# A change to a kernel

A Trainium2 kernel in Tile for eight cores. Each change is traced through the code before it is run; then its result is given, and at the end why.

## The inputs

From the reference program:

~~~python
kernel_name = 'mk_xattn_ffn_d2_seqx_r8_c8fb27'
~~~

The reference program's inputs, by name, type and shape, before any split over the cores:

~~~text
x: bfloat16 [64, 128, 128]
ctx_1024: bfloat16 [64, 120, 128]
L0_xattn_Wq: bfloat16 [128, 128]
L0_xattn_bq: bfloat16 [128]
L0_xattn_Wkv: bfloat16 [128, 256]
L0_xattn_bkv: bfloat16 [256]
L0_xattn_Wproj: bfloat16 [128, 128]
L0_xattn_bproj: bfloat16 [128]
L0_xattn_gq: bfloat16 [8]
L0_xattn_gk: bfloat16 [8]
L0_ffn_w1: bfloat16 [512, 128]
L0_ffn_conv_w: bfloat16 [512, 1, 3]
L0_ffn_conv_b: bfloat16 [512]
L0_ffn_w2: bfloat16 [128, 512]
L1_xattn_w1_w: bfloat16 [128, 128]
L1_xattn_w1_b: bfloat16 [128]
L1_xattn_w2_w: bfloat16 [128, 256]
L1_xattn_w2_b: bfloat16 [128]
L1_ffn_gate_w: bfloat16 [128, 8]
L1_ffn_Wg: bfloat16 [8, 128, 256]
L1_ffn_Wu: bfloat16 [8, 128, 256]
L1_ffn_Wd: bfloat16 [8, 256, 128]
~~~

## The kernel

This version passes the check below.

~~~python
import numpy as np
import concourse.bass as bass
import concourse.tile as tile
from concourse import mybir
ACT = mybir.ActivationFunctionType
ALU = mybir.AluOpType
AX = mybir.AxisListType
F32 = mybir.dt.float32
BF16 = mybir.dt.bfloat16
I32 = mybir.dt.int32
D = 128
SC = 120
BL = 8
NB = 4
NG = BL // NB
H = 16
HD = 8
HID = 512
E = 8
I2 = 256
MAGIC = 12582912.0
NPE = (4, 8)
SCORE_BOUND = 60.0
def input_shard_spec():
    sh = ("core_a", "core_b", "hbm")
    return {"x": (sh, None, None), "ctx_1024": (sh, None, None)}
def kernel(tc, ins, outs):
    nc = tc.nc
    out = outs[0]
    V, A, P, T = nc.vector, nc.scalar, nc.gpsimd, nc.tensor
    with (
        tc.sbuf_pool(name="const", bufs=1) as cp,
        tc.sbuf_pool(name="work0", bufs=2) as wp0,
        tc.sbuf_pool(name="work1", bufs=2) as wp1,
        tc.psum_pool(name="pmm0", bufs=2) as pmm0,
        tc.psum_pool(name="pmm1", bufs=2) as pmm1,
    ):
        wps, pmms = (wp0, wp1), (pmm0, pmm1)
        last = {}
        def after(inst, *names):
            for n in names:
                if n in last:
                    tc.add_manual_dep(inst.ins, last[n].ins.name, mybir.DependencyInfo(
                        mybir.DependencyClass.NoSync, mybir.DependencyReason.DATA), reason="table order")
            return inst
        def mm(g):
            return pmms[g].tile([128, 512], F32, name=f"mm{g}", tag="mm")
        def mmb(g):
            return pmms[g].tile([128, 1024], BF16, name=f"mmb{g}", tag="mm")
        def bc(ap, shape):
            return ap.broadcast_to(shape)
        nc.scalar.preload_act_table_set("natural_log_exp_and_others")
        ident = cp.tile([128, 128], BF16, name="ident")
        V.memset(ident[:], 1.0)
        P.affine_select(out=ident[:], in_=ident[:], compare_op=ALU.is_equal, fill=0.0,
                        base=0, pattern=[[-1, 128]], channel_multiplier=1)
        xin = cp.tile([128, BL, D], BF16, name="xin")
        xr = ins["x"].rearrange("b s d -> s b d")
        ctx = cp.tile([SC, BL, D], BF16, name="ctx")
        cr = ins["ctx_1024"].rearrange("b s d -> s b d")
        wkv = cp.tile([D, 2 * D], BF16, name="wkv")
        wq = cp.tile([D, D], BF16, name="wq")
        grow = cp.tile([1, 2, HD], BF16, name="grow")
        for i, nm in enumerate(("L0_xattn_gq", "L0_xattn_gk")):
            (nc.sync if i else nc.scalar).dma_start(out=grow[:, i, :], in_=ins[nm][:].unsqueeze(0))
        nc.sync.dma_start(out=xin[:, 0:NB, :], in_=xr[:, 0:NB, :])
        nc.scalar.dma_start(out=wkv[:], in_=ins["L0_xattn_Wkv"][:, :])
        nc.scalar.dma_start(out=ctx[:, 0:NB, :], in_=cr[:, 0:NB, :])
        nc.sync.dma_start(out=wq[:], in_=ins["L0_xattn_Wq"][:, :])
        brow = cp.tile([128, 5 * 512], BF16, name="brow")
        zrow = cp.tile([128, 512], BF16, name="zrow")
        V.memset(zrow[:], 0.0)
        V.memset(brow[:, 0:1536], 0.0)
        onesk = cp.tile([128, 128], BF16, name="onesk")
        V.memset(onesk[:], 0.0)
        V.memset(onesk[0:1, :], 1.0)
        V.memset(brow[:, 1536:2560], 0.0)
        def row(src, n, off, rep):
            nc.gpsimd.dma_start(
                out=brow[0:1, off:off + rep * n].rearrange("p (r n) -> p r n", r=rep),
                in_=src[:].unsqueeze(0).unsqueeze(0).broadcast_to([1, rep, n]),
            )
        row(ins["L0_xattn_bkv"], 256, 512, 2)
        row(ins["L0_xattn_bq"], 128, 0, 4)
        gqk = cp.tile([D, 2], BF16, name="gqk")
        for i, nm in enumerate(("L0_xattn_gq", "L0_xattn_gk")):
            nc.gpsimd.dma_start(
                out=gqk[:, i:i + 1],
                in_=ins[nm][:].unsqueeze(0).broadcast_to([H, HD]).unsqueeze(2),
            )
        hmask = cp.tile([128, 4], F32, name="hmask")
        msrc = np.zeros((128, 4), np.float32)
        for p in range(128):
            msrc[p, (p // HD) % 4] = 1.0
        nc.sync.dma_start(out=hmask[:], in_=nc.inline_tensor(msrc, name="hmask_src")[:, :])
        nc.sync.dma_start(out=xin[:, NB:, :], in_=xr[:, NB:, :])
        nc.scalar.dma_start(out=ctx[:, NB:, :], in_=cr[:, NB:, :])
        row(ins["L0_xattn_bproj"], 128, 1024, 4)
        row(ins["L0_ffn_conv_b"], 512, 1536, 1)
        row(ins["L1_xattn_w2_b"], 128, 2048, 4)
        bq4, bkv2, bproj4, convb, w2b4 = (brow[:, i * 512:(i + 1) * 512] for i in range(5))
        w1 = cp.tile([128, 4, D], BF16, name="w1")
        nc.sync.dma_start(out=w1[:], in_=ins["L0_ffn_w1"].rearrange("(c h) d -> h c d", h=128))
        wproj = cp.tile([D, D], BF16, name="wproj")
        nc.sync.dma_start(out=wproj[:], in_=ins["L0_xattn_Wproj"][:, :])
        w2 = cp.tile([128, HID], BF16, name="w2")
        nc.sync.dma_start(out=w2[:], in_=ins["L0_ffn_w2"][:, :])
        cw = cp.tile([128, 4, 3], BF16, name="cw")
        nc.sync.dma_start(out=cw[:], in_=ins["L0_ffn_conv_w"].rearrange("(c h) o k -> h c (o k)", h=128))
        l1w1 = cp.tile([D, D], BF16, name="l1w1")
        nc.sync.dma_start(out=l1w1[:], in_=ins["L1_xattn_w1_w"][:, :])
        l1b1 = cp.tile([D, 1], BF16, name="l1b1")
        nc.gpsimd.dma_start(out=l1b1[:], in_=ins["L1_xattn_w1_b"][:].unsqueeze(1))
        l1w2 = cp.tile([D, 2 * D], BF16, name="l1w2")
        nc.sync.dma_start(out=l1w2[:], in_=ins["L1_xattn_w2_w"][:, :])
        gw = cp.tile([D, E], BF16, name="gw")
        nc.sync.dma_start(out=gw[:], in_=ins["L1_ffn_gate_w"][:, :])
        selsrc = np.zeros((128, 4, 128), np.float32)
        for t in range(128):
            for k in range(2):
                selsrc[t, (t % 2) * 2 + k, 64 * k + t // 2] = 1.0
        sel32 = cp.tile([128, 4, 128], F32, name="sel32")
        nc.sync.dma_start(out=sel32[:], in_=nc.inline_tensor(selsrc.reshape(128, 512), name="sel_src")[:, :]
                          .rearrange("p (a b) -> p a b", a=4))
        wg = cp.tile([D, E, I2], BF16, name="wg")
        nc.sync.dma_start(out=wg[:], in_=ins["L1_ffn_Wg"].rearrange("e d i -> d e i"))
        wu = cp.tile([D, E, I2], BF16, name="wu")
        nc.sync.dma_start(out=wu[:], in_=ins["L1_ffn_Wu"].rearrange("e d i -> d e i"))
        wd = cp.tile([128, E, 2, D], BF16, name="wd")
        nc.sync.dma_start(out=wd[:], in_=ins["L1_ffn_Wd"].rearrange("e (c i) d -> i e c d", i=128))
        onesf = cp.tile([128, 128], F32, name="onesf")
        P.memset(onesf[:], 1.0)
        gvec = cp.tile([D, 1], F32, name="gvec")
        P.tensor_scalar(gvec[:], gqk[:, 0:1], float(1.0 / np.sqrt(HD)), None, op0=ALU.mult)
        P.tensor_tensor(out=gvec[:], in0=gvec[:], in1=gqk[:, 1:2], op=ALU.mult)
        vaug = cp.tile([SC, BL, H, HD + 1], BF16, name="vaug")
        P.memset(vaug[:, :, :, HD:HD + 1], 1.0)
        xqT = cp.tile([128, BL, 130], BF16, name="xqT")
        P.memset(xqT[:, :, 0:130:129], 0.0)
        sel = cp.tile([128, 4, 128], BF16, name="sel")
        esel = cp.tile([128, E, 128], BF16, name="esel")
        P.memset(esel[:], 1.0)
        P.affine_select(out=esel[:], in_=esel[:], compare_op=ALU.is_equal, fill=0.0,
                        base=0, pattern=[[-1, E], [0, 128]], channel_multiplier=1)
        gprod = cp.tile([1, HD], F32, name="gprod")
        V.scalar_tensor_tensor(out=gprod[:], in0=grow[:, 0, :], scalar=float(np.sqrt(HD)), in1=grow[:, 1, :],
                               op0=ALU.mult, op1=ALU.mult)
        bound = cp.tile([1, 1], F32, name="bound")
        V.tensor_reduce(out=bound[:], in_=gprod[:], axis=AX.X, op=ALU.max, apply_absolute_value=True)
        warm = mm(1)
        for _ in range(9):
            T.matmul(warm[:], lhsT=zrow[:, 0:128], rhs=zrow[:], start=True, stop=True)
        bound_reg = nc.values_load(bound[:].bitcast(I32))
        mhalf = cp.tile([128, NB], F32, name="mhalf")
        P.memset(mhalf[:], -0.5)
        magic = cp.tile([128, 1], F32, name="magic")
        V.memset(magic[:], MAGIC)
        epsc = cp.tile([128, 2], F32, name="epsc")
        V.memset(epsc[:, 0:1], 1e-5)
        V.memset(epsc[:, 1:2], 1e-6)
        def rsqrt_act(g, dst, src, ei, scale, n):
            p = dst.shape[0]
            t = wps[g].tile([128, 64], F32, name="rs_l", bufs=2)[:p, 0:n]
            A.activation(out=t, in_=src, func=ACT.Ln, bias=epsc[:p, ei:ei + 1], scale=scale)
            return A.activation(out=dst, in_=t, func=ACT.Exp, scale=-0.5)
        def ln_stats(g, xs, act=False):
            st = wps[g].tile([128, NB, 6], F32, name="ln_st")
            mv = wps[g].tile([128, NB, 2], F32, name="ln_mv")
            rstd = wps[g].tile([128, NB], F32, name="ln_rstd")
            for b in range(NB):
                V.bn_stats(out=st[:, b, :], in_=xs[:, b, :])
            for b in range(NB):
                V.bn_aggr(out=mv[:, b, :], in_=st[:, b, :])
            if act:
                rsqrt_act(g, rstd[:], mv[:, :, 1], 0, 1.0, NB)
            else:
                P.tensor_scalar(rstd[:], mv[:, :, 1], 1e-5, None, op0=ALU.add)
                P.tensor_tensor(out=rstd[:], in0=rstd[:], in1=mhalf[:], op=ALU.pow)
            return mv, rstd
        def ln_transposed(g, xs, name, first=False):
            mv, rstd = ln_stats(g, xs, first)
            xn = wps[g].tile([128, NB, D], BF16, name="xn", bufs=1)
            for b in range(NB):
                (P if b == NB - 1 and not first else V).tensor_scalar(xn[:, b, :], xs[:, b, :], mv[:, b, 0:1], rstd[:, b:b + 1],
                                                        op0=ALU.subtract, op1=ALU.mult)
            xnT = wps[g].tile([128, NB * 128], BF16, name=name, bufs=1)
            ps = mmb(g)
            for b in range(NB):
                T.transpose(ps[:, b * 128:(b + 1) * 128], xn[:, b, :], ident[:])
            cpy = (V.tensor_copy if first and g else A.copy)(out=xnT[:], in_=ps[:, 0:NB * 128])
            if first and g == 0:
                last["xnT"] = cpy
            return xnT
        ctxT = cp.tile([128, BL, SC], BF16, name="ctxT")
        KT = cp.tile([128, BL, SC], BF16, name="KT")
        kk = cp.tile([128, BL, SC], BF16, name="kk")
        cb = cp.tile([128, BL, SC], BF16, name="cb")
        P.memset(cb[:], 0.0)
        gTs = [cp.tile([128, NB * 128], BF16, name=f"gT{g}") for g in range(NG)]
        for gt in gTs:
            P.memset(gt[:], 0.0)
        cv = cp.tile([SC, BL, D], BF16, name="cv")
        def fl(t, g):
            return t[:, g * NB:(g + 1) * NB, :].rearrange("p b s -> p (b s)")
        def context(g):
            bs = range(g * NB, (g + 1) * NB)
            if g == 0:
                pt = psc[0].tile([128, 2, 1024], BF16, name="pt", tag="sc")
                pkk = psc[0].tile([128, 2, 512], F32, name="pkk", tag="sc")
            ps = pt[:, 0] if g == 0 else mmb(g)
            for i, b in enumerate(bs):
                T.transpose(ps[:, i * SC:(i + 1) * SC], ctx[:, b, :], ident[:SC, :SC])
            last["ctxT"] = A.copy(out=fl(ctxT, g), in_=ps[:, 0:NB * SC])
            khat = wps[g].tile([SC, NB, D], BF16, name="khat", bufs=1)
            ss = wps[g].tile([SC, NB * H], F32, name="kss")
            rk = wps[g].tile([SC, NB * H], F32, name="krk")
            pks = []
            for i0 in range(0, NB, 2):
                pk = pkk[:, i0 // 2] if g == 0 else mm(g)
                T.matmul(pk[:SC, :], lhsT=onesk[:, :SC], rhs=bkv2, start=True, stop=False, skip_group_check=True)
                for i in range(2):
                    T.matmul(pk[:SC, i * 256:(i + 1) * 256], lhsT=ctxT[:, g * NB + i0 + i, :], rhs=wkv[:],
                             start=False, stop=True, skip_group_check=True)
                pkv = pk[:SC, :].rearrange("p (b t h d) -> p b t h d", b=2, t=2, h=H)
                pks.append(pkv)
                sq = wps[g].tile([SC, 2, H, HD], F32, name="ksq")
                A.activation(out=sq[:], in_=pkv[:, :, 0], func=ACT.Square)
                A.copy(out=vaug[:, g * NB + i0:g * NB + i0 + 2, :, 0:HD], in_=pkv[:, :, 1])
                V.tensor_reduce(out=ss[:, i0 * H:(i0 + 2) * H], in_=sq[:].rearrange("p b h d -> p (b h) d"),
                                axis=AX.X, op=ALU.add)
            last["krk"] = rsqrt_act(g, rk[:], ss[:], 1, 1.0 / HD, NB * H)
            for i in range(NB):
                V.tensor_tensor(
                    out=khat[:, i, :].rearrange("p (h d) -> p h d", h=H),
                    in0=pks[i // 2][:, i % 2, 0],
                    in1=bc(rk[:, i * H:(i + 1) * H].unsqueeze(2), [SC, H, HD]), op=ALU.mult)
            ps = pt[:, 1] if g == 0 else mmb(g)
            for i, b in enumerate(bs):
                T.transpose(ps[:, i * SC:(i + 1) * SC], khat[:, i, :], ident[:SC, :SC])
            V.tensor_scalar(fl(KT, g), ps[:, 0:NB * SC], gvec[:, 0:1], None, op0=ALU.mult)
        inv_sqrt_d = float(1.0 / np.sqrt(D))
        def context_l1(g, l1w2T):
            bs = range(g * NB, (g + 1) * NB)
            cT = fl(ctxT, g)
            ps = mm(g)
            T.matmul(ps[:, 0:NB * SC], lhsT=l1w1[:], rhs=cT, start=True, stop=True)
            A.activation(out=fl(kk, g), in_=ps[:, 0:NB * SC], func=ACT.Copy, scale=inv_sqrt_d)
            ps = mm(g)
            T.matmul(ps[0:1, 0:NB * SC], lhsT=l1b1[:], rhs=cT, start=True, stop=True)
            A.activation(out=fl(cb, g)[0:1], in_=ps[0:1, 0:NB * SC], func=ACT.Copy, scale=inv_sqrt_d)
            ps = mm(g)
            for i, b in enumerate(bs):
                T.matmul(ps[:SC, i * 128:(i + 1) * 128], lhsT=ctxT[:, b, :], rhs=l1w2T[:, 1, :], start=True, stop=True)
            A.copy(out=fl(cv, g), in_=ps[:SC, 0:512])
        def prep_scales():
            def absmean(w, n, name):
                rs = cp.tile([128, 1], F32, name=name + "_rs")
                junk = wps[1].tile([128, 512], BF16, name="junk", bufs=1)
                after(A.activation(out=junk[:], in_=w, func=ACT.Abs, accum_out=rs[:]), "xnT" if name == "wm1" else "krk")
                ps = psc[0].tile([128, 2, 512], F32, name="wsum", tag="sc")
                T.matmul(ps[:, 0, 0:1], lhsT=onesf[:], rhs=rs[:], start=True, stop=True)
                m = cp.tile([128, 2], F32, name=name + "_m")
                V.tensor_scalar(m[:, 0:1], ps[:, 0, 0:1], 1.0 / n, 1e-5, op0=ALU.mult, op1=ALU.max)
                V.reciprocal(out=m[:, 1:2], in_=m[:, 0:1])
                return m
            w1f = w1[:].rearrange("p c d -> p (c d)")
            wm1 = absmean(w1f, HID * D, "wm1")
            wm2 = absmean(w2[:], HID * D, "wm2")
            return wm1, wm2
        def prep_ternary(wm1, wm2):
            def ternary(eng, w, m, name):
                t = cp.tile([128, 512], F32, name=name + "t")
                i = cp.tile([128, 512], BF16, name=name + "i")
                eng.tensor_scalar(t[:], w, m[:, 1:2], MAGIC, op0=ALU.mult, op1=ALU.add)
                eng.tensor_scalar(t[:], t[:], MAGIC + 1.0, MAGIC - 1.0, op0=ALU.min, op1=ALU.max)
                eng.tensor_scalar(i[:], t[:], MAGIC, None, op0=ALU.subtract)
                return i
            w1f = w1[:].rearrange("p c d -> p (c d)")
            w1i = ternary(V, w1f, wm1, "w1")
            w1j = cp.tile([128, 3, 512], BF16, name="w1j")
            for j in range(3):
                V.tensor_tensor(out=w1j[:, j, :].rearrange("p (c d) -> p c d", c=4), in0=w1i[:].rearrange("p (c d) -> p c d", c=4),
                                in1=bc(cw[:, :, j:j + 1], [128, 4, 128]), op=ALU.mult)
            w2i = ternary(P, w2[:], wm2, "w2")
            return wm1, wm2, w1j, w2i
        def prep_ffn(wm1, wm2, w1j, w2i):
            w1c = cp.tile([128, 3, 512], BF16, name="w1c")
            w2T = cp.tile([128, 4, 128], BF16, name="w2T")
            for src, dst in ((w1j[:, 0, :], w1c[:, 0, :]), (w1j[:, 1, :], w1c[:, 1, :]), (w1j[:, 2, :], w1c[:, 2, :]),
                             (w2i[:], w2T[:].rearrange("p c d -> p (c d)"))):
                ps = mmb(0)
                for c in range(4):
                    T.transpose(ps[:, c * 128:(c + 1) * 128], src[:, c * 128:(c + 1) * 128], ident[:])
                V.tensor_copy(out=dst, in_=ps[:, 0:512])
            return wm1, wm2, w1c, w2T
        def prep_l1():
            g = 1
            l1w2T = cp.tile([128, 2, 128], BF16, name="l1w2T")
            ps = mmb(g)
            for c in range(2):
                T.transpose(ps[:, c * 128:(c + 1) * 128], l1w2[:, c * 128:(c + 1) * 128], ident[:])
            A.copy(out=l1w2T[:].rearrange("p c d -> p (c d)"), in_=ps[:, 0:256])
            P.tensor_copy(out=sel[:], in_=sel32[:])
            return l1w2T
        def l0_q(g, x0):
            pq = mm(g)
            T.matmul(pq[:], lhsT=onesk[:], rhs=bq4, start=True, stop=False, skip_group_check=True)
            xnT = ln_transposed(g, x0, "xnT", True)
            for b in range(NB):
                T.matmul(pq[:, b * 128:(b + 1) * 128], lhsT=xnT[:, b * 128:(b + 1) * 128], rhs=wq[:],
                         start=False, stop=True, skip_group_check=True)
            sq = wps[g].tile([128, NB * 128], F32, name="qsq", bufs=1)
            A.activation(out=sq[:], in_=pq[:], func=ACT.Square)
            ss = wps[g].tile([128, NB * H], F32, name="qss")
            V.tensor_reduce(out=ss[:], in_=sq[:].rearrange("p (n d) -> p n d", d=HD), axis=AX.X, op=ALU.add)
            rq = wps[g].tile([128, NB * H], F32, name="qrq")
            rsqrt_act(g, rq[:], ss[:], 1, 1.0 / HD, NB * H)
            qhat = wps[g].tile([128, NB, D], BF16, name="qhat", bufs=1)
            V.tensor_tensor(
                out=qhat[:].rearrange("p b (h d) -> p (b h) d", h=H),
                in0=pq[:].rearrange("p (n d) -> p n d", d=HD),
                in1=bc(rq[:].unsqueeze(2), [128, NB * H, HD]), op=ALU.mult)
            ps = mmb(g)
            for b in range(NB):
                T.transpose(ps[:, b * 128:(b + 1) * 128], qhat[:, b, :], ident[:])
            qm = wps[g].tile([128, NB, 4, 128], BF16, name="qm", bufs=1)
            pv = ps[:, 0:512].rearrange("p (b s) -> p b s", b=NB)
            for j in range(4):
                if j % 2 and g == 0:
                    A.activation(out=qm[:, :, j, :], in_=pv, func=ACT.Copy, scale=hmask[:, j:j + 1])
                else:
                    V.tensor_scalar(qm[:, :, j, :], pv, hmask[:, j:j + 1], None, op0=ALU.mult)
            return qm
        selm = cp.tile([128, H, SC], BF16, name="selm")
        def prep_selm():
            P.memset(selm[:], 1.0)
            for r in range(0, 128, 32):
                P.affine_select(out=selm[r:r + 32], in_=selm[r:r + 32], compare_op=ALU.is_equal, fill=0.0,
                                base=0, pattern=[[-1, H], [0, SC]], channel_multiplier=1)
        def row_max(g, b, gb, qm):
            nmx = wps[g].tile([128, 4, 32], BF16, name="nmx", bufs=1)
            V.memset(nmx[:], 0.0)
            for r in range(4):
                ps = mm(g)
                for j in range(4):
                    T.matmul(ps[:, j * SC:(j + 1) * SC], lhsT=qm[r * 32:r * 32 + 32, b, j, :],
                             rhs=KT[r * 32:r * 32 + 32, gb, :], start=True, stop=True)
                V.tensor_reduce(out=nmx[:, 0, r * 4:r * 4 + 4], in_=ps[:, 0:4 * SC].rearrange("p (j s) -> p j s", j=4),
                                axis=AX.X, op=ALU.max, negate=True)
            V.tensor_copy(out=nmx[:, 1:4, :], in_=bc(nmx[:, 0:1, :], [128, 3, 32]))
            ps = mmb(g)
            T.transpose(ps[:, 0:128], nmx[:].rearrange("p r k -> p (r k)"), ident[:])
            mT = wps[g].tile([128, 128], BF16, name="mT", bufs=1)
            V.tensor_copy(out=mT[:], in_=ps[:, 0:128])
            return mT
        def l0_attn(g, qm, x0, x1, bounded):
            for b0 in range(0, NB, 2):
                po = mm(g)
                for bi in range(2):
                    b = b0 + bi
                    gb = g * NB + b
                    pT = wps[g].tile([SC, H, 128], BF16, name="pT", tag="big")
                    if not bounded:
                        mT = row_max(g, b, gb, qm)
                    for ih in range(2):
                        sc = psc[0].tile([128, 2, 512], F32, name="sc", tag="sc")
                        for i in range(2):
                            r = (ih * 2 + i) * 32
                            T.matmul(sc[:SC, i, :], lhsT=KT[r:r + 32, gb, :],
                                     rhs=qm[r:r + 32, b].rearrange("p j s -> p (j s)"), start=True, stop=bounded,
                                     skip_group_check=not bounded)
                            if not bounded:
                                for j in range(4):
                                    T.matmul(sc[:SC, i, j * 128:(j + 1) * 128], lhsT=selm[r:r + 32, r // 8 + j, :],
                                             rhs=mT[r:r + 32, :], start=False, stop=(j == 3), skip_group_check=True)
                        last["exp0"] = A.activation(out=pT[:, ih * 8:(ih + 1) * 8, :].rearrange("p h s -> p (h s)"),
                                                    in_=sc[:SC].rearrange("p i n -> p (i n)"), func=ACT.Exp)
                    for h in range(H):
                        o = bi * 144 + h * 9
                        T.matmul(po[:, o:o + 9], lhsT=pT[:, h, :], rhs=vaug[:, gb, h, :], start=True, stop=True)
                pov = po[:, 0:288].rearrange("p (n e) -> p n e", e=9)
                rd = wps[g].tile([128, 2 * H], F32, name="rd")
                V.reciprocal(out=rd[:], in_=pov[:, :, 8])
                o_sb = wps[g].tile([128, 2, D], BF16, name="o_sb")
                V.tensor_tensor(out=o_sb[:].rearrange("p b (h d) -> p (b h) d", h=H), in0=pov[:, :, 0:8],
                                in1=bc(rd[:].unsqueeze(2), [128, 2 * H, HD]), op=ALU.mult)
                pt = mmb(g)
                for bi in range(2):
                    T.transpose(pt[:, bi * 128:(bi + 1) * 128], o_sb[:, bi, :], ident[:])
                oT = wps[g].tile([128, 256], BF16, name="oT")
                V.tensor_copy(out=oT[:], in_=pt[:, 0:256])
                pp = mm(g)
                T.matmul(pp[:, 0:256], lhsT=onesk[:], rhs=bproj4[:, 0:256], start=True, stop=False, skip_group_check=True)
                for bi in range(2):
                    T.matmul(pp[:, bi * 128:(bi + 1) * 128], lhsT=oT[:, bi * 128:(bi + 1) * 128], rhs=wproj[:],
                             start=False, stop=True, skip_group_check=True)
                V.tensor_tensor(out=x1[:, b0:b0 + 2, :].rearrange("p b d -> p (b d)"), in0=pp[:, 0:256],
                                in1=x0[:, b0:b0 + 2, :].rearrange("p b d -> p (b d)"), op=ALU.add)
        def l0_ffn_up(g, x1, wm1, wm2, w1c, w2T):
            mv, rstd = ln_stats(g, x1)
            c = wps[g].tile([128, NB, D], F32, name="xc", bufs=1)
            for b in range(NB):
                if g == 0:
                    V.tensor_scalar(c[:, b, :], x1[:, b, :], mv[:, b, 0:1], -1.0, op0=ALU.subtract, op1=ALU.mult)
                else:
                    A.activation(out=c[:, b, :], in_=x1[:, b, :], func=ACT.Identity, bias=mv[:, b, 0:1], scale=-1.0)
            am = wps[g].tile([128, NB], F32, name="am")
            V.tensor_reduce(out=am[:], in_=c[:], axis=AX.X, op=ALU.max, apply_absolute_value=True)
            V.tensor_tensor(out=am[:], in0=am[:], in1=rstd[:], op=ALU.mult)
            V.tensor_scalar(am[:], am[:], 1e-5, -1.0 / 127.0, op0=ALU.max, op1=ALU.mult)
            qs = wps[g].tile([128, NB, 2], F32, name="qs")
            V.reciprocal(out=qs[:, :, 0], in_=am[:])
            V.tensor_tensor(out=qs[:, :, 0], in0=qs[:, :, 0], in1=rstd[:], op=ALU.mult)
            V.tensor_scalar(qs[:, :, 1], am[:], wm1[:, 0:1], -1.0, op0=ALU.mult, op1=ALU.mult)
            V.tensor_tensor(out=c[:], in0=c[:], in1=bc(qs[:, :, 0:1], [128, NB, D]), op=ALU.mult)
            V.tensor_scalar(c[:], c[:], 127.0, MAGIC, op0=ALU.min, op1=ALU.add)
            xq = wps[g].tile([128, NB, D], BF16, name="xq", bufs=1)
            for b in range(NB):
                V.tensor_scalar(xq[:, b, :], c[:, b, :], MAGIC, qs[:, b, 1:2], op0=ALU.subtract, op1=ALU.mult)
            ps = mmb(g)
            for b in range(NB):
                T.transpose(ps[:, b * 128:(b + 1) * 128], xq[:, b, :], ident[:])
            (V.tensor_copy if g == 0 else A.copy)(out=xqT[:, g * NB:(g + 1) * NB, 1:129], in_=ps[:, 0:512].rearrange("p (b s) -> p b s", b=NB))
            hss = []
            for b0 in range(0, NB, 2):
                hs = wps[g].tile([128, 2, HID], F32, name="hs", tag="big")
                ph = psc[0].tile([128, 2, 512], F32, name="ph", tag="sc")
                for bi in range(2):
                    gb = g * NB + b0 + bi
                    T.matmul(ph[:, bi, :], lhsT=onesk[:], rhs=convb, start=True, stop=False)
                    for j in range(3):
                        T.matmul(ph[:, bi, :], lhsT=xqT[:, gb, j:j + 128], rhs=w1c[:, j, :], start=False, stop=(j == 2))
                    last["silu0"] = after(A.activation(out=hs[:, bi, :], in_=ph[:, bi, :], func=ACT.Silu), "exp0")
                hss.append(hs)
            return hss
        def l0_ffn_down(g, x1, x2, hss, wm1, wm2, w1c, w2T):
            for b0 in range(0, NB, 2):
                hs = hss[b0 // 2]
                a2 = wps[g].tile([128, 2, 3], F32, name="a2")
                V.tensor_reduce(out=a2[:, :, 0], in_=hs[:], axis=AX.X, op=ALU.max, apply_absolute_value=True)
                V.tensor_scalar(a2[:, :, 0], a2[:, :, 0], 1e-5, 1.0 / 127.0, op0=ALU.max, op1=ALU.mult)
                V.reciprocal(out=a2[:, :, 1], in_=a2[:, :, 0])
                V.tensor_scalar(a2[:, :, 2], a2[:, :, 0], wm2[:, 0:1], None, op0=ALU.mult)
                for bi in range(2):
                    b = b0 + bi
                    A.activation(out=hs[:, bi, :], in_=hs[:, bi, :], func=ACT.Identity, bias=magic[:, 0:1],
                                 scale=a2[:, bi, 1:2])
                    hq = wps[g].tile([128, HID], BF16, name="hq")
                    V.tensor_scalar(hq[:], hs[:, bi, :], MAGIC, 127.0, op0=ALU.subtract, op1=ALU.min)
                    ps = mmb(g)
                    for cc in range(4):
                        T.transpose(ps[:, cc * 128:(cc + 1) * 128], hq[:, cc * 128:(cc + 1) * 128], ident[:])
                    hqT = wps[g].tile([128, 4, 128], BF16, name="hqT")
                    A.copy(out=hqT[:].rearrange("p c s -> p (c s)"), in_=ps[:, 0:512])
                    py = mm(g)
                    for cc in range(4):
                        T.matmul(py[:, 0:128], lhsT=hqT[:, cc, :], rhs=w2T[:, cc, :], start=(cc == 0), stop=(cc == 3))
                    V.scalar_tensor_tensor(out=x2[:, b, :], in0=py[:, 0:128], scalar=a2[:, bi, 2:3], in1=x1[:, b, :],
                                           op0=ALU.mult, op1=ALU.add)
        def l1_attn(g, x2, x3, l1w2T):
            xnT = ln_transposed(g, x2, "xnT")
            ps = mm(g)
            for b in range(NB):
                gb = g * NB + b
                T.matmul(ps[:, b * SC:(b + 1) * SC], lhsT=xnT[:, b * 128:(b + 1) * 128], rhs=kk[:, gb, :],
                         start=True, stop=False)
                T.matmul(ps[:, b * SC:(b + 1) * SC], lhsT=onesk[:], rhs=cb[:, gb, :], start=False, stop=True)
            sv = ps[:, 0:NB * SC].rearrange("p (b s) -> p b s", b=NB)
            nm = wps[g].tile([128, NB], F32, name="nm")
            V.tensor_reduce(out=nm[:], in_=sv, axis=AX.X, op=ALU.max, negate=True)
            pr = wps[g].tile([128, NB, SC], BF16, name="pr", bufs=1)
            sm = wps[g].tile([128, NB], F32, name="sm")
            for b in range(NB):
                last[f"exp1_{g}"] = after(
                    A.activation(out=pr[:, b, :], in_=sv[:, b, :], func=ACT.Exp, bias=nm[:, b:b + 1],
                                 accum_out=sm[:, b:b + 1]), "silu0")
            V.reciprocal(out=sm[:], in_=sm[:])
            prn = wps[g].tile([128, NB, SC], BF16, name="prn", bufs=1)
            for b in range(NB):
                V.tensor_scalar(prn[:, b, :], pr[:, b, :], sm[:, b:b + 1], None, op0=ALU.mult)
            ps = mmb(g)
            for b in range(NB):
                T.transpose(ps[:SC, b * 128:(b + 1) * 128], prn[:, b, :], ident[:])
            prT = wps[g].tile([SC, NB * 128], BF16, name="prT", bufs=1)
            A.copy(out=prT[:], in_=ps[:SC, 0:512])
            po = mm(g)
            T.matmul(po[:], lhsT=onesk[:], rhs=w2b4, start=True, stop=False, skip_group_check=True)
            for b in range(NB):
                gb = g * NB + b
                sl_ = slice(b * 128, (b + 1) * 128)
                T.matmul(po[:, sl_], lhsT=xnT[:, sl_], rhs=l1w2T[:, 0, :], start=False, stop=False, skip_group_check=True)
                T.matmul(po[:, sl_], lhsT=prT[:, sl_], rhs=cv[:, gb, :], start=False, stop=True, skip_group_check=True)
            V.tensor_tensor(out=x3[:].rearrange("p b d -> p (b d)"), in0=po[:],
                            in1=x2[:].rearrange("p b d -> p (b d)"), op=ALU.add)
        def moe_pre(g, x3):
            xnT = ln_transposed(g, x3, "xnTm")
            pl = mm(g)
            for b in range(NB):
                T.matmul(pl[:, b * E:(b + 1) * E], lhsT=xnT[:, b * 128:(b + 1) * 128], rhs=gw[:], start=True, stop=True)
            lv = pl[:, 0:NB * E].rearrange("p (b e) -> p b e", b=NB)
            mx = wps[g].tile([128, NB], F32, name="mx")
            V.tensor_reduce(out=mx[:], in_=lv, axis=AX.X, op=ALU.max)
            ex = wps[g].tile([128, NB, E], F32, name="ex")
            V.tensor_tensor(out=ex[:], in0=lv, in1=bc(mx[:].unsqueeze(2), [128, NB, E]), op=ALU.subtract)
            A.activation(out=ex[:], in_=ex[:], func=ACT.Tanh, scale=0.5)
            rx = wps[g].tile([128, NB, E], F32, name="rx")
            V.tensor_scalar(rx[:], ex[:], -1.0, 1.0, op0=ALU.mult, op1=ALU.add)
            V.reciprocal(out=rx[:], in_=rx[:])
            V.scalar_tensor_tensor(out=ex[:], in0=ex[:], scalar=1.0, in1=rx[:], op0=ALU.add, op1=ALU.mult)
            V.tensor_reduce(out=mx[:], in_=ex[:], axis=AX.X, op=ALU.add)
            V.reciprocal(out=mx[:], in_=mx[:])
            gt = wps[g].tile([128, NB, E], BF16, name="gt")
            V.tensor_tensor(out=gt[:], in0=ex[:], in1=bc(mx[:].unsqueeze(2), [128, NB, E]), op=ALU.mult)
            ps = mmb(g)
            for b in range(NB):
                T.transpose(ps[:E, b * 128:(b + 1) * 128], gt[:, b, :], ident[:])
            gT = gTs[g]
            V.tensor_copy(out=gT[0:E, :], in_=ps[:E, 0:512])
            return xnT, gT
        gdram = nc.dram_tensor("gate_rows", [NG, E, NB * 128], BF16)
        gbc = cp.tile([128, E, NB * 128], BF16, name="gbc")
        def moe_gated(g, pgu, xnT, gT):
            xg = cp.tile([128, E, NB * 128], BF16, name=f"xg{g}")
            npe = NPE[g]
            if npe < E:
                nc.sync.dma_start(out=gdram[g, npe:E, :], in_=gT[npe:E, :])
            for e in range(npe, E, 2):
                nc.sync.dma_start(out=gbc[:, e:e + 2, :], in_=gdram[g, e:e + 2, :].partition_broadcast(128))
            for e in range(E):
                if e >= npe:
                    (P if e % 2 else V).tensor_tensor(out=xg[:, e, :], in0=gbc[:, e, :], in1=xnT[:], op=ALU.mult)
                    continue
                ps = pgu.tile([128, 512], F32, name="gbp", tag="gu") if g == 0 else mm(g)
                T.matmul(ps[:], lhsT=esel[:, e, :], rhs=gT[:], start=True, stop=True)
                if e % 2 == 0:
                    V.tensor_tensor(out=xg[:, e, :], in0=ps[:], in1=xnT[:], op=ALU.mult)
                else:
                    gb = wps[g].tile([128, 512], BF16, name="gb")
                    A.copy(out=gb[:], in_=ps[:])
                    P.tensor_tensor(out=xg[:, e, :], in0=gb[:], in1=xnT[:], op=ALU.mult)
            return xnT, xg
        def moe(g, pgu, xnT, xg, x3, y_out):
            py = mm(g)
            for q in range(2):
                for j in range(2):
                    o = (q * 2 + j) * 128
                    for k in range(2):
                        T.matmul(py[:, o:o + 128], lhsT=sel[:, j * 2 + k, :], rhs=x3[:, q * 2 + k, :],
                                 start=(o == 0 and k == 0), stop=False, skip_group_check=True)
            for e in range(E):
                for c in range(2):
                    if g == 1 and (e * 2 + c) % 3 == 2:
                        pg, pu = mm(0)[:], mm(0)[:]
                    else:
                        pg, pu = (pgu.tile([128, 512], F32, name="gu", tag="gu")[:] for _ in range(2))
                    T.matmul(pg, lhsT=wg[:, e, c * 128:(c + 1) * 128], rhs=xnT[:], start=True, stop=True)
                    T.matmul(pu, lhsT=wu[:, e, c * 128:(c + 1) * 128], rhs=xg[:, e, :], start=True, stop=True)
                    s = wps[g].tile([128, 512], BF16, name="s", bufs=3)
                    after(A.activation(out=s[:], in_=pg, func=ACT.Silu), "exp1_1")
                    hh = wps[g].tile([128, 512], BF16, name="hh", bufs=3)
                    if (e * 2 + c) % 4 == 3:
                        ub = wps[g].tile([128, 512], BF16, name="gb")
                        A.copy(out=ub[:], in_=pu)
                        P.tensor_tensor(out=hh[:], in0=ub[:], in1=s[:], op=ALU.mult)
                    else:
                        V.tensor_tensor(out=hh[:], in0=pu, in1=s[:], op=ALU.mult)
                    for q in range(2):
                        for j in range(2):
                            o = (q * 2 + j) * 128
                            T.matmul(py[:, o:o + 128], lhsT=hh[:, q * 256 + j:(q + 1) * 256:2], rhs=wd[:, e, c, :],
                                     start=False, stop=(e == E - 1 and c == 1), skip_group_check=True)
            V.tensor_copy(out=y_out, in_=py[:])
        def moe_pair(g, q, pgu, xnT, xg, x3, y_out):
            ts = slice(q * 256, (q + 1) * 256)
            py = mm(g)
            for j in range(2):
                for k in range(2):
                    T.matmul(py[:, j * 128:(j + 1) * 128], lhsT=sel[:, j * 2 + k, :], rhs=x3[:, q * 2 + k, :],
                             start=(j == 0 and k == 0), stop=False, skip_group_check=True)
            for e in range(E):
                for c in range(2):
                    if (e * 2 + c) % 3 == 2:
                        gu = mm(0)
                    else:
                        gu = pgu.tile([128, 512], F32, name="gu", tag="gu")
                    ws = slice(c * 128, (c + 1) * 128)
                    T.matmul(gu[:, 0:256], lhsT=wg[:, e, ws], rhs=xnT[:, ts], start=True, stop=False, skip_group_check=True)
                    T.matmul(gu[:, 256:512], lhsT=wu[:, e, ws], rhs=xg[:, e, ts], start=False, stop=True, skip_group_check=True)
                    s = wps[g].tile([128, 256], BF16, name="sh", bufs=4)
                    after(A.activation(out=s[:], in_=gu[:, 0:256], func=ACT.Silu), "exp1_1")
                    hh = wps[g].tile([128, 256], BF16, name="hhh", bufs=4)
                    V.tensor_tensor(out=hh[:], in0=gu[:, 256:512], in1=s[:], op=ALU.mult)
                    for j in range(2):
                        T.matmul(py[:, j * 128:(j + 1) * 128], lhsT=hh[:, j:256:2], rhs=wd[:, e, c, :],
                                 start=False, stop=(e == E - 1 and c == 1), skip_group_check=True)
            V.tensor_copy(out=y_out, in_=py[:, 0:256])
        x1 = cp.tile([128, BL, D], F32, name="x1")
        x2 = cp.tile([128, BL, D], F32, name="x2")
        x3 = cp.tile([128, BL, D], BF16, name="x3")
        def sl(t, g):
            return t[:, g * NB:(g + 1) * NB, :]
        psc = [None]
        def forward(bounded):
            with tc.block(schedule_with_timeline_sim=True):
                with tc.psum_pool(name="psc", bufs=2) as psc[0]:
                    last.clear()
                    if not bounded:
                        prep_selm()
                    qms = [l0_q(0, sl(xin, 0))]
                    context(0)
                    wsc = prep_scales()
                    context(1)
                    qms.append(l0_q(1, sl(xin, 1)))
                    wsc = prep_ternary(*wsc)
                    l0_attn(0, qms[0], sl(xin, 0), sl(x1, 0), bounded)
                    l0_attn(1, qms[1], sl(xin, 1), sl(x1, 1), bounded)
                    ffnw = prep_ffn(*wsc)
                    hss = l0_ffn_up(0, sl(x1, 0), *ffnw)
                    l1w2T = prep_l1()
                    context_l1(0, l1w2T)
                    l0_ffn_down(0, sl(x1, 0), sl(x2, 0), hss, *ffnw)
                    hss = l0_ffn_up(1, sl(x1, 1), *ffnw)
                with tc.psum_pool(name="pgu", bufs=4, reuse_waits="tile") as pgu:
                    l1_attn(0, sl(x2, 0), sl(x3, 0), l1w2T)
                    l0_ffn_down(1, sl(x1, 1), sl(x2, 1), hss, *ffnw)
                    context_l1(1, l1w2T)
                    g0 = moe_pre(0, sl(x3, 0))
                    l1_attn(1, sl(x2, 1), sl(x3, 1), l1w2T)
                    pre = [moe_gated(0, pgu, *g0)]
                    g1 = moe_pre(1, sl(x3, 1))
                    pre.append(moe_gated(1, pgu, *g1))
                    ov = out.rearrange("(r g q) s d -> g r (q s) d", r=8, g=NG, q=4).rearrange("g r (q p j) d -> g r p q (j d)", q=2, j=2)
                    for g, q in ((0, None), (1, 0), (1, 1)):
                        w = NB * 128 if q is None else 256
                        yo = cp.tile([128, w], BF16, name=f"yo{g}{q}")
                        if q is None:
                            moe(g, pgu, *pre[g], sl(x3, g), yo[:])
                        else:
                            moe_pair(g, q, pgu, *pre[g], sl(x3, g), yo[:])
                        ev = cp.tile([128, 8, w], BF16, name=f"ev{g}{q}")
                        with tc.collective(replica_groups=[list(range(8))], shared_outs=[ev[:]], sems=1) as cc:
                            (recv,) = cc.sems
                            inc = cc.remote_dma_broadcast_einops(ev[:], yo[:], remote_sem=recv, repeat="R p f -> S p R f")
                            cc.wait_inc(recv, inc, acquire=[ev[:]])
                        if q is None:
                            for r in range(8):
                                nc.sync.dma_start(out=ov[g, r], in_=ev[:, r, :].rearrange("p (q n) -> p q n", q=2))
                        else:
                            for r in range(0, 8, 2):
                                eng = nc.sync if r % 4 == 0 or q == 0 else nc.scalar
                                eng.dma_start(out=ov[g, r:r + 2, :, q, :].rearrange("r p n -> p r n"), in_=ev[:, r:r + 2, :])
        with tc.If(bound_reg < int(np.float32(SCORE_BOUND).view(np.int32))) as small:
            forward(True)
        with small.Else():
            forward(False)
~~~

## The check

Each version is built for the chip and then run in the instruction-level simulator with its race detector on. The run must end, and the outputs must be finite and agree with the reference within bounds. A version can fail by a data race, a semaphore race, a deadlock, NaN or inf, wrong values, a read of memory that it has not written, or a refusal by the build. The simulator fills memory that was never written with NaN and refuses most reads of bytes that still belong to an earlier tile. Tile gives a tile its slot at its first write; tiles of one tag take their slots in the order in which the code first writes them, while other ready work may be reordered; a deadlock over slots is found when the kernel is built.

## Change 1, to the kernel above

~~~diff
--- before.py
+++ after.py
@@ -43,6 +43,9 @@
                     tc.add_manual_dep(inst.ins, last[n].ins.name, mybir.DependencyInfo(
                         mybir.DependencyClass.NoSync, mybir.DependencyReason.DATA), reason="table order")
             return inst
+        def load_table(func, *names):
+            with tc.high_priority():
+                return after(A.activation(out=warm[:], in_=magic[:], func=func, scale=0.0), *names)
         def mm(g):
             return pmms[g].tile([128, 512], F32, name=f"mm{g}", tag="mm")
         def mmb(g):
@@ -155,6 +158,7 @@
         P.memset(mhalf[:], -0.5)
         magic = cp.tile([128, 1], F32, name="magic")
         V.memset(magic[:], MAGIC)
+        warm = cp.tile([128, 1], F32, name="warm")
         epsc = cp.tile([128, 2], F32, name="epsc")
         V.memset(epsc[:, 0:1], 1e-5)
         V.memset(epsc[:, 1:2], 1e-6)
@@ -398,21 +402,23 @@
                                 in1=x0[:, b0:b0 + 2, :].rearrange("p b d -> p (b d)"), op=ALU.add)
         def l0_ffn_up(g, x1, wm1, wm2, w1c, w2T):
             mv, rstd = ln_stats(g, x1)
+            rng = wps[g].tile([128, 2, NB], F32, name="rng")
+            for b0 in range(0, NB, 2):
+                V.tensor_reduce(out=rng[:, 0, b0:b0 + 2], in_=x1[:, b0:b0 + 2, :], axis=AX.X, op=ALU.max)
+                V.tensor_reduce(out=rng[:, 1, b0:b0 + 2], in_=x1[:, b0:b0 + 2, :], axis=AX.X, op=ALU.min)
             c = wps[g].tile([128, NB, D], F32, name="xc", bufs=1)
-            for b in range(NB):
-                if g == 0:
-                    V.tensor_scalar(c[:, b, :], x1[:, b, :], mv[:, b, 0:1], -1.0, op0=ALU.subtract, op1=ALU.mult)
-                else:
-                    A.activation(out=c[:, b, :], in_=x1[:, b, :], func=ACT.Identity, bias=mv[:, b, 0:1], scale=-1.0)
+            V.tensor_tensor(out=rng[:, 0, :], in0=rng[:, 0, :], in1=mv[:, :, 0], op=ALU.subtract)
+            V.tensor_tensor(out=rng[:, 1, :], in0=mv[:, :, 0], in1=rng[:, 1, :], op=ALU.subtract)
             am = wps[g].tile([128, NB], F32, name="am")
-            V.tensor_reduce(out=am[:], in_=c[:], axis=AX.X, op=ALU.max, apply_absolute_value=True)
+            V.tensor_tensor(out=am[:], in0=rng[:, 0, :], in1=rng[:, 1, :], op=ALU.max)
             V.tensor_tensor(out=am[:], in0=am[:], in1=rstd[:], op=ALU.mult)
-            V.tensor_scalar(am[:], am[:], 1e-5, -1.0 / 127.0, op0=ALU.max, op1=ALU.mult)
+            V.tensor_scalar(am[:], am[:], 1e-5, 1.0 / 127.0, op0=ALU.max, op1=ALU.mult)
             qs = wps[g].tile([128, NB, 2], F32, name="qs")
             V.reciprocal(out=qs[:, :, 0], in_=am[:])
             V.tensor_tensor(out=qs[:, :, 0], in0=qs[:, :, 0], in1=rstd[:], op=ALU.mult)
-            V.tensor_scalar(qs[:, :, 1], am[:], wm1[:, 0:1], -1.0, op0=ALU.mult, op1=ALU.mult)
-            V.tensor_tensor(out=c[:], in0=c[:], in1=bc(qs[:, :, 0:1], [128, NB, D]), op=ALU.mult)
+            V.tensor_scalar(qs[:, :, 1], am[:], wm1[:, 0:1], None, op0=ALU.mult)
+            for b in range(NB):
+                V.tensor_scalar(c[:, b, :], x1[:, b, :], mv[:, b, 0:1], qs[:, b, 0:1], op0=ALU.subtract, op1=ALU.mult)
             V.tensor_scalar(c[:], c[:], 127.0, MAGIC, op0=ALU.min, op1=ALU.add)
             xq = wps[g].tile([128, NB, D], BF16, name="xq", bufs=1)
             for b in range(NB):
@@ -614,18 +620,21 @@
                     wsc = prep_ternary(*wsc)
                     l0_attn(0, qms[0], sl(xin, 0), sl(x1, 0), bounded)
                     l0_attn(1, qms[1], sl(xin, 1), sl(x1, 1), bounded)
+                    load_table(ACT.Silu, "exp0")
                     ffnw = prep_ffn(*wsc)
                     hss = l0_ffn_up(0, sl(x1, 0), *ffnw)
                     l1w2T = prep_l1()
                     context_l1(0, l1w2T)
                     l0_ffn_down(0, sl(x1, 0), sl(x2, 0), hss, *ffnw)
                     hss = l0_ffn_up(1, sl(x1, 1), *ffnw)
+                    load_table(ACT.Exp, "silu0")
                 with tc.psum_pool(name="pgu", bufs=4, reuse_waits="tile") as pgu:
                     l1_attn(0, sl(x2, 0), sl(x3, 0), l1w2T)
                     l0_ffn_down(1, sl(x1, 1), sl(x2, 1), hss, *ffnw)
                     context_l1(1, l1w2T)
                     g0 = moe_pre(0, sl(x3, 0))
                     l1_attn(1, sl(x2, 1), sl(x3, 1), l1w2T)
+                    load_table(ACT.Silu, "exp1_1")
                     pre = [moe_gated(0, pgu, *g0)]
                     g1 = moe_pre(1, sl(x3, 1))
                     pre.append(moe_gated(1, pgu, *g1))
~~~

### Trace

1. Hunks in order.
 - A new helper `load_table` issues a ScalarE activation from `magic` into `warm`, under `tc.high_priority()`, with NoSync edges to the named entries of `last`.
 - `warm = cp.tile([128, 1], F32, name="warm")` is a new const tile. It rebinds the Python name that held `mm(1)`.
 - `l0_ffn_up` gains a `rng` tile `[128, 2, NB]` in the work pool. Row max and min replace the centred `c` plus abs-max, the signs in `am` and `qs` change, and `c` is now formed by one two-scalar op per b.
 - `forward` gains three `load_table` calls: Silu after "exp0", Exp after "silu0", Silu after "exp1_1".

2. Which `warm` does the helper write?
 - `load_table` is a closure, so the name is looked up at call time. The calls sit in `forward`, which runs at the bottom of `kernel`.
 - By then `warm = cp.tile(...)` has replaced `warm = mm(1)`. The nine warm-up matmuls used the old object before the rebind.
 - The PSUM tile's name is "mm1" and its tag "mm", so the const-pool name "warm" collides with nothing. The target is an SBUF fp32 `[128, 1]`, legal for ScalarE.

3. Who writes the helper's input, and are its values finite?
 - `V.memset(magic[:], MAGIC)` fills all 128 rows before the If, so `magic` is written.
 - The Trainium skill's ScalarE page gives func(scale*in + bias). With scale 0.0 and no bias given, this is 0*12582912 + 0 = 0.
 - Silu(0) = 0 and Exp(0) = 1, both finite. `warm` is never read, so its value reaches no output.

4. Can the new edges make a cycle?
 - First call: `last["exp0"]` is the exp of `l0_attn(1)`, b = 3, ih = 1, already issued in code. The edge makes the dummy later than that exp.
 - Second call: `last["silu0"]` is the Silu of `l0_ffn_up(1)`, b0 = 2, bi = 1.
 - Third call: `last["exp1_1"]` is the exp of `l1_attn(1)`, b = 3.
 - Every edge points from an earlier instruction to a newer one. The helper's return value is never stored in `last`, so no later instruction waits on a dummy through `after`.
 - Besides that, it reads `magic`, written before the If, and there is write-after-write on `warm`, between the three dummies, all on ScalarE and in code order.
 - High priority can raise an instruction among ready ones, but the edge keeps it behind its exp or Silu. It holds no PSUM slot and no rotating work slot, so it cannot block a slot release. No cycle arises.

5. Does the Else branch inherit edges from the If branch? `last.clear()` opens `forward`, and each name is set again before its helper call. `warm`, like `x1` and `ctxT`, is a const tile first written inside the branch. Both branches write it in full and neither reads it, so nothing stale is consumed.

6. Does an activation need a table that the dummy displaced?
 - After the second dummy, `l1_attn` runs Exp, `l0_ffn_down(1)` runs Identity and `moe_pre(0)` runs Tanh. After the third, `moe_pre(1)` still runs Tanh.
 - The ScalarE page says a back-end pass puts a load before every activation that needs one. A dummy therefore changes only where loads fall, not which function is evaluated.

7. Row ranges by hand.
 - b0 = 0: input `x1[:, 0:2, :]` is `[128, 2, 128]`. Reducing X gives `[128, 2]` into `rng[:, 0, 0:2]`, and min goes into `rng[:, 1, 0:2]`.
 - b0 = 2 fills columns 2:4. All 8 columns of `rng` are written before the subtracts.
 - The `x1` argument is the g half, `sl(x1, g)`, and `l0_attn` wrote b0:b0+2 for both b0 values. Every byte read has a writer.

8. Is the new `am` the old one?
 - Old: max over d of |mean − x|. New: max(max − mean, mean − min). Subtraction is monotone under rounding, so the largest magnitude is the same fp32 number.
 - The subtracts write `rng` in place with an identical pattern, so each element overwrites only itself. `mv[:, :, 0]` is `[128, 4]` with step 2, matching `[128, 4]`. All operands start at partition 0, so there is no quadrant mismatch.

9. Signs.
 - Old: `am` was multiplied by −1/127, so `qs0` was negative, and c = −(x − mean) times a negative gave +(x − mean)·rstd·127/amax. `qs1` was am·wm1·(−1), positive.
 - New: `am` is positive, `qs0` = rstd/am is positive, and c = (x − mean)·qs0 is the same positive form. `qs1` = am·wm1 is positive. All the flips cancel together; leaving one out would have negated `xq`, but none was left out.
 - For a row with normalised maximum 3: am = 3/127, so the peak c is 127. `min 127` then `+MAGIC` rounds as before, and the low side at about −127 also rounds to −127.

10. Is the two-scalar op legal and ordered?
 - `V.tensor_scalar(c[:, b, :], x1[:, b, :], mv[:, b, 0:1], qs[:, b, 0:1], ...)` has two pointer scalars, both F32. The Vector page requires two `[P, 1]` scalars to share a dtype.
 - Loop b = 0 to 3 fills all of `c` before the whole-tile `c[:]` clamp.
 - The Vector page warns that a same-engine read of a just-written scalar can be stale without a semaphore. `qs` is a Tile tile, and its dependency tracking places the wait.
 - `rstd` is written by Pool, and `am * rstd` is tracked likewise.

11. Space.
 - Padded to 32 bytes, the const pool sums to 120096 bytes per partition. Work0 is 46528 and work1 is 45504, in all 212128 before the change.
 - `warm` adds 32. `rng` is 32 bytes with two buffers in two pools, so 128. The new total is 212288.
 - 208 KiB is 212992, which leaves 704 bytes. It is tight but fits; the page's figure is approximate, so a small residue stays open.

12. What of the removed blocks? The ScalarE Identity for g = 1 and the Vector subtract for g = 0 only wrote `c`, and the new loop writes all of `c` instead. `c` has bufs=1 and one instance per g per forward, so slot order is unchanged. `hs`, `ph` and the "sc" tag are untouched.

13. Weighing. No fault was met. The riskiest new access is the high-priority write of `warm`; it is closed by `after(..., *names)` pointing only at earlier instructions, and by nothing reading `warm`. Remaining doubts are the narrow SBUF margin and the unprinted `tc.high_priority`. The forecast is that the version passes.

Verdict before the run: it passes the check (chance of passing: 88 in 100).

### Result

The version passed the check.

## Why change 1 passed

A near version produced NaN or inf:

~~~text
concourse.bass_interp.WorkerFailure: Worker process crashed during simulation: 1 (exit code 1), 2 (exit code 1), 3 (exit code 1), 4 (exit code 1), 5 (exit code 1), 6 (exit code 1), 7 (exit code 1), 8 (exit code 1)
Worker 1 raised bass_rust.NonfiniteError: dt.float32@magic_204_set:[[1, 128], [1, 1]]_acted has 128 nonfinite elements, 100%
(The other workers' errors are in this exception's `raised`, and on stderr.)
~~~

From that version to this one:

~~~diff
--- before.py
+++ after.py
@@ -46,5 +46,5 @@
         def load_table(func, *names):
             with tc.high_priority():
-                return after(A.activation(out=warm[:], in_=magic[:], func=func), *names)
+                return after(A.activation(out=warm[:], in_=magic[:], func=func, scale=0.0), *names)
         def mm(g):
             return pmms[g].tile([128, 512], F32, name=f"mm{g}", tag="mm")
~~~

The easiest place to break is the value that the new table-loading activation computes. Its only input is `magic`, set by `V.memset(magic[:], MAGIC)` to 12582912.0, and one of the three calls asks for `ACT.Exp`. The ScalarE page gives out = func(scale * in + bias). With `scale=0.0` and no bias, every function receives 0, so Silu gives 0 and Exp gives 1.

The near version differs in that argument alone: `A.activation(out=warm[:], in_=magic[:], func=func)`. There Exp receives 12582912, its exponential is far beyond the fp32 range, and the result is infinite. The message names a `[1, 128], [1, 1]` fp32 operand derived from `magic`, passed through an activation, with 128 nonfinite elements, 100%. That is the Exp call: only `load_table` passes `magic` as `in_`, and Silu of the same number would be finite. The message shows that the simulator stops on the nonfinite result itself, even though `warm` is never read.

The quantiser rewrite holds because two signs change together: `qs[:, :, 1]` loses its `-1.0`, and `c` is formed as x minus mean. The sign of `am`, now positive, enters both `qs[:, :, 0]` and `qs[:, :, 1]`, so it cancels in `xq`. The max of the two ranges equals the old absolute maximum. The edges in `load_table` point only from instructions already issued, so they close no cycle.

On a chip. No chip run of this version is shown, and a pass in the simulator leaves that open.

The trace in hindsight. The forecast was right. Step 3 decided it: it put scale 0.0 into func(scale*in + bias) and obtained finite values for Silu and Exp. Its remark that `warm` is never read, "so its value reaches no output", is true, but the near version shows that this alone would not save the run. Steps 8 and 9 close the arithmetic rewrite. One remark in step 9 is too wide: leaving out the flip of `c` or of `qs[:, :, 1]` would have negated `xq`, but leaving out that of `am` would not, since its sign enters `xq` twice. The conclusion of step 9 stands. The pass settles the doubts left open in steps 11 and 13, for the build and the simulator: the space fits and the high-priority helper builds. Step 13 rested partly on the unprinted `tc.high_priority`.

To carry over. When an activation is added only to load a table, compute func(scale * in + bias) for every function passed to it. In this check a nonfinite result of an activation stops the run even if nothing reads it.
